# A change to a kernel

A Trainium2 kernel in raw Bass. Each change is traced through the code before it is run; then its result is given, and at the end why.

## The inputs

From the reference program:

~~~python
kernel_name = 'mk_early_fusion_d1_tok_img768_r4_316690'
~~~

The reference program's inputs, by name, type and shape:

~~~text
x: float32 [16, 3, 112, 112]
txt: float32 [16, 128, 192]
L0_tok_pl_w: float32 [192, 3, 16, 16]
L0_tok_pl_b: float32 [192]
L0_tok_pl_dw: float32 [192, 1, 3, 3]
L0_tok_pl_pw: float32 [192, 192, 1, 1]
L0_tok_pl_pwb: float32 [192]
L0_tok_pg_w1: float32 [192, 768, 1, 1]
L0_tok_pg_b1: float32 [192]
L0_tok_pg_dw: float32 [192, 1, 3, 3]
L0_tok_pg_pw: float32 [192, 192, 1, 1]
L0_tok_pg_pwb: float32 [192]
L0_tok_pg_w2: float32 [192, 192, 1, 1]
L0_tok_pg_b2: float32 [192]
L0_tok_alpha: float32 [1, 192, 1, 1]
L0_tok_f1_dw: float32 [192, 1, 3, 3]
L0_tok_f1_pw: float32 [192, 192, 1, 1]
L0_tok_f1_pwb: float32 [192]
L0_tok_f2_dw: float32 [192, 1, 3, 3]
L0_tok_f2_pw: float32 [192, 192, 1, 1]
L0_tok_f2_pwb: float32 [192]
L0_tok_f3_dw: float32 [192, 1, 3, 3]
L0_tok_f3_pw: float32 [192, 192, 1, 1]
L0_tok_f3_pwb: float32 [192]
L0_tok_ln_g: float32 [192]
L0_tok_ln_b: float32 [192]
L0_tok_cls: float32 [1, 1, 192]
L0_attn_w_qkv: float32 [192, 576]
L0_attn_b_qkv: float32 [576]
L0_attn_scale: float32 [12]
L0_attn_w_proj: float32 [192, 192]
L0_attn_b_proj: float32 [192]
L0_ffn_frac: float32 [2, 256]
L0_ffn_Wq: float32 [192, 192]
L0_ffn_bq: float32 [192]
L0_ffn_Wk: float32 [192, 192]
L0_ffn_bk: float32 [192]
L0_ffn_Wv: float32 [192, 192]
L0_ffn_bv: float32 [192]
L0_ffn_Wo: float32 [192, 192]
L0_ffn_bo: float32 [192]
L0_ffn_gamma: float32 []
L0_ffn_ln1_g: float32 [192]
L0_ffn_ln1_b: float32 [192]
L0_ffn_ln2_g: float32 [192]
L0_ffn_ln2_b: float32 [192]
L0_ffn_Wg: float32 [4, 192]
L0_ffn_bg: float32 [4]
L0_ffn_W1: float32 [4, 192, 768]
L0_ffn_b1: float32 [4, 768]
L0_ffn_W2: float32 [4, 768, 192]
L0_ffn_b2: float32 [4, 192]
~~~

## The kernel

This version passes the check below. Parts that the changes do not touch are left out, as marked.

~~~python
from contextlib import ExitStack
import numpy as np
import concourse.bass as bass
from concourse import mybir
F32 = mybir.dt.float32
BF16 = mybir.dt.bfloat16
F32R = mybir.dt.float32r
I32 = mybir.dt.int32
ALU = mybir.AluOpType
ACT = mybir.ActivationFunctionType
AX = mybir.AxisListType
B, D, HEADS, HD = 16, 192, 12, 16
HC = D // 2
HH = HEADS // 2
# ... lines 15 to 17 left out
NTXT = 128
NB = NI + 1
T = NTXT + NB
T2 = 2 * T
TP = NTXT + 64
# ... lines 23 to 35 left out
TERMS = 6
SROWS = TERMS * HD
XW = 3 * 128
XN = 2 * NTXT + 64 + NB
# ... lines 40 to 53 left out
CHAIN_STEPS = {"dve_tok": 15, "dve_front0": 19, "dve_front1": 10, "dve_norm1": 13, "dve_split": 8, "dve_max0": 8, "dve_max1": 8,
               "dve_out0": 1, "dve_out1": 1, "dve_x2": 27, "dve_moe": 16, "act_deviation": 2}
FILL = {
    "start": 4, "norm": 1, "query": 4, "key": 3, "value": 0, "kc": 2, "g": 2, "u": 1, "ss": 2,
# ... lines 58 to 60 left out
    "next query": 2,
}
FILL_A7 = {
    "start": 4, "norm": 4, "query": 4, "key": 0, "value": 0, "kc": 1, "g": 2, "u": 1, "ss": 2,
# ... lines 65 to 67 left out
    "next query": 2,
}
FILL_B7 = {
    "start": 0, "norm": 0, "query": 3, "key": 2, "value": 0, "kc": 0, "g": 0, "u": 0, "ss": 17,
# ... lines 72 to 74 left out
    "next query": 0,
}
WARM = {
    "norm": 4, "query": 9, "key": 6, "value": 0, "kc": 4, "g": 3, "u": 5, "ss": 4,
# ... lines 79 to 81 left out
    "next query": 9, "start": 0,
# ... lines 83 to 92 left out
def build(nc, a):
    ctx = ExitStack()
    with ctx:
# ... lines 96 to 113 left out
        masks = sb("masks", [128, T2], BF16)
# ... lines 115 to 132 left out
        kst = [sb(f"kst{s}", [128, HEADS, 2 * TP], BF16) for s in range(2)]
        va = [sb(f"va{s}", [128, 4, HEADS, VW]) for s in range(2)]
        PS = ctx.enter_context(nc.psum_tensor("PS", [128, 8, 512], F32))
        scr_q = [nc.dram_tensor(f"scr_q{s}", (2, 3, HD, HH * 2 * TP), BF16).ap() for s in range(2)]
        scr_k = [nc.dram_tensor(f"scr_k{s}", (2, 3, HD, HH * 2 * TP), BF16).ap() for s in range(2)]
# ... lines 138 to 141 left out
        with ExitStack() as tk:
# ... lines 143 to 146 left out
            masks_f = tsb("masks_f", [128, T2])
# ... lines 148 to 185 left out
            with nc.Block() as block:
# ... lines 187 to 271 left out
                def _(dve):
                    ch = Chain(dve, tdve, 0, 0)
                    for s in range(2):
                        nc.vector.memset(kst[s][SROWS:128, :, :], 1.0)
# ... lines 276 to 419 left out
        q32 = [sb(f"q32{s}", [HC, 2, 2, TP]) for s in range(2)]
        k32 = sb("k32", [HC, 2, 2, TP])
        rem = sb("rem", [HC, 2, 2, TP])
        qs = sb("qs", [HC, 2, 3, 2 * TP], BF16)
        ks = sb("ks", [HC, 2, 3, 2 * TP], BF16)
        qst = [sb(f"qst{s}", [128, HEADS, 2 * TP], BF16) for s in range(2)]
        mx = sb("mx", [128, 3, HEADS])
# ... lines 427 to 429 left out
        mrows = sb("mrows", [3 * HEADS, 2 * TP], BF16)
        probs = sb("probs", [128, PROB_UNITS, 3, T2])
# ... lines 432 to 446 left out
        flat_qst = qst[1][:].rearrange("p h j -> p (h j)").bitcast(F32)
        W1_PARTS = ((0, 0, 1536, flat_probs[:, 0:1536]), (0, 1536, 3072, flat_probs[:, 1536:3072]),
                    (1, 0, 2304, flat_qst[:, 0:2304]), (1, 2304, 3072, flat_probs[:, 3072:3840]))
        both = ("xn_ready xT_psum xT_ready q_psum q_f32 k_psum k_f32 v_psum v_ready q_split k_split "
                "q_stored k_stored q_stacked k_stacked s_psum s_used m_split mT_psum m_rows m_stacked e_psum e_done "
                "pv_psum o_ready oT_psum on_ready oc_psum oc_ready pr_psum pr_read res_ready").split()
        S = {(n, s): sem(f"{n}{s}") for n in both for s in range(2)}
# ... lines 454 to 460 left out
        def at(n, per, k):
            return n * per + k
        def chain(eng, name, r):
            return Chain(eng, S[name], CHAIN_STEPS[name], r)
        def text(t):
            return t[:, :, 0:2 * NTXT].rearrange("p h (b j) -> p h b j", b=2)
        def images(t, n=NB):
            return t[:, :, 2 * NTXT:XW].rearrange("p h (b j) -> p h b j", b=2)[:, :, :, 0:n]
# ... lines 469 to 539 left out
                elif not odd:
                    act.wait_ge(S["ct_psum"], at(m, 1, 1))
                    nc.scalar.copy(combT[:, 0:XN], PS[0:E, 4, 0:XN]).then_inc(S["ct_ready"], 1)
        class MoeDve(Moe):
            def expert(self, e):
                dve, m = self.eng, self.m
                if e == 0:
                    dve.wait_ge(S["comb_ready"], at(m, 1, 1))
                dve.wait_ge(S["h_used"], at(m, UNITS, FT * (e + 1)))
                for i in range(3):
                    ins = nc.vector.scalar_tensor_tensor(out=acc[:, i, :], in0=tile_psum((6, 7), i),
                                                         scalar=comb[:, i, e:e + 1], in1=(acc if e else x2)[:, i, :],
                                                         op0=ALU.mult, op1=ALU.add)
                ins.then_inc(S["y_used"], 1)
                dve.wait_ge(S["y_used"], at(m, E + 1, e + 1))
            def bias(self):
                dve, m = self.eng, self.m
                dve.wait_ge(S["bias_psum"], at(m, 1, 1))
                nc.vector.tensor_tensor(acc[:, 0:2, :], PS[:, 6, 0:2 * D].rearrange("p (i d) -> p i d", i=2), acc[:, 0:2, :],
                                        ALU.add)
                nc.vector.tensor_tensor(acc[:, 2, :], PS[:, 7, 0:D], acc[:, 2, :], ALU.add).then_inc(S["y_used"], 1)
                dve.wait_ge(S["y_used"], at(m, E + 1, E + 1))
            def step(self, u, odd):
                if u == UNITS and odd:
                    self.bias()
                elif u and u % FT == 0 and (odd or u == UNITS):
                    self.expert(u // FT - 1)
            def finish(self):
                dve, m = self.eng, self.m
                ch = chain(dve, "dve_moe", m)
                dve_moments(dve, ch, 1, acc)
                dve.wait_ge(S["stored"], at(m, 80, 1))
                ch.link(dve_scaled(1, acc, fin))
                ch.link(nc.vector.tensor_tensor(fin[:], fin[:], row(R_L2G, 3), ALU.mult))
                ch.link(nc.vector.tensor_tensor(fin[:], fin[:], row(R_L2B, 3), ALU.add))
                dve.wait_ge(S["fin_h1"], at(m, 1, 1))
                nc.vector.tensor_tensor(fin[:], fin[:], h1_fin[:], ALU.add).then_inc(S["fin_ready"], 1)
                ch.end()
        class NoMoe:
            def rest(self):
                pass
            def point(self, name, u=None):
                pass
            def finish(self):
                pass
        def pe_warm(n):
            for _ in range(n):
                nc.tensor.matmul(PS[:, 7, 0:T2], ident_bf[:], masks[:], start=True, stop=True)
        class WarmPe(NoMoe):
            def point(self, name, u=None):
                pe_warm(WARM[name] if u is None else WARM[name][u])
        def moe_of(cls, eng, m, fill):
            return NoMoe() if m is None else cls(eng, m, fill)
        def pe_turn_in(pe, s, r):
            pe.wait_ge(S["xn_ready", s], at(r, 1, 1))
            for h in range(2):
                for i in range(3):
                    ins = nc.tensor.transpose(PS[0:HC, front(s, r)[h], 128 * i:128 * i + 128], xn[s][:, i, HC * h:HC * h + HC],
                                              ident[:])
            ins.then_inc(S["xT_psum", s], 1)
        def pe_project(pe, banks, w, x, done):
            for m in range(2):
                for k in range(2):
                    ins = nc.tensor.matmul(PS[0:HC, banks[m], 0:XN], w_at[:, w, k, HC * m:HC * m + HC], x[:, k, 0:XN],
                                           start=(k == 0), stop=(k == 1))
            ins.then_inc(done, 1)
        def pe_tokens(banks, w, x, done):
            for i in range(3):
                for k in range(2):
                    ins = nc.tensor.matmul(tile_psum(banks, i), tile_cols(x, k, i), w_at[:, w, k, :],
                                           start=(k == 0), stop=(k == 1))
            ins.then_inc(done, 1)
        def pe_query(pe, s, r):
            pe.wait_ge(S["xT_ready", s], at(r, 1, 1))
            pe_project(pe, front(s, r), 4 * s, xT[s], S["q_psum", s])
        def pe_key(pe, s, r):
            if s:
                pe.wait_ge(S["xc_ready"], at(r, 1, 1))
            pe.wait_ge(S["q_f32", s], at(r, 1, 1))
            pe_project(pe, front(s, r), 4 * s + 1, xc if s else xT[0], S["k_psum", s])
# ... lines 620 to 654 stand in the diff
            plain_wait(pe)
            for i in range(3):
                src = mpart[:, i, :, :].rearrange("p c h -> p (c h)")
                ins = nc.tensor.transpose(PS[0:3 * HEADS, 3, 128 * i:128 * i + 128], src, ident[:])
            ins.then_inc(S["mT_psum", s], 1)
        def pe_exp_pass(pe, s, r, moe):
            pe.wait_ge(S["s_used", s], at(r, 3 * HH, 3 * HH))
            pe.wait_ge(S["m_stacked", s], at(r, 48, 48))
            for u in range(HH):
                pe_logits(pe, s, r, u, SROWS + 3, kst[s], qst[s], S["e_done", s], S["e_psum", s])
                moe.point(("exp", s), u)
                if u % 2 == 0 and u:
                    pe_values(pe, s, r, u // 2 - 1)
            pe_values(pe, s, r, HH // 2 - 1)
        def pe_values(pe, s, r, g):
            pe.wait_ge(S["e_done", s], at(r, 3 * HH, 6 * g + 6))
            if g:
                pe.wait_ge(S["o_ready", s], at(r, 3, g))
            for b in range(2):
                for i in range(2):
                    for q in range(4):
                        h = 4 * g + q
                        slot = h // 2 % PROB_UNITS
                        pr = probs[:, slot, h % 2, T * b:T * b + T] if i == 0 else \
                            probs[:, slot, 2, T * (h % 2):T * (h % 2) + T]
                        ins = nc.tensor.matmul(PS[32 * q:32 * q + VW, 3, T * b:T * b + T], va[s][:, 2 * i + b, h, :],
                                               pr, start=(i == 0), stop=(i == 1), skip_group_check=True)
            ins.then_inc(S["pv_psum", s], 1)
        def pe_out(pe, s, r, moe):
            pe.wait_ge(S["o_ready", s], at(r, 3, 3))
            for i in range(3):
                for g in range(3):
                    ins = nc.tensor.transpose(PS[:, i, 128 * g:128 * g + 128], osb[:, g, 128 * i:128 * i + 128], ident[:])
            ins.then_inc(S["oT_psum", s], 1)
            moe.point(("turn", s))
            pe.wait_ge(S["on_ready", s], at(r, 1, 1))
            for h in range(2):
                for i in range(3):
                    ins = nc.tensor.transpose(PS[0:HC, h, 128 * i:128 * i + 128], on[:, i, HC * h:HC * h + HC], ident[:])
            ins.then_inc(S["oc_psum", s], 1)
# ... lines 695 to 707 stand in the diff
            for h in range(2):
                for i in range(2):
                    for c in range(2):
                        half = slice(HC * h, HC * h + HC)
# ... lines 712 to 717 stand in the diff
                for c in range(2):
# ... lines 719 to 724 stand in the diff
                ins = nc.tensor.matmul(PS[0:HC, (2, 3)[h], 0:T2], same_head[:], rem[:, h, :, 0:T], start=True, stop=True)
            ins.then_inc(S["ss_psum"], 1)
        def pe_round(pe, a, b, nxt, m, fill):
            moe = WarmPe() if m is None else moe_of(MoePe, pe, m, fill)
            if m is not None:
                pe.wait_ge(S["w_split"], 1)
            moe.point("start")
# ... lines 732 to 754 stand in the diff
                pe_exp_pass(pe, 0, a, moe)
                moe.point(("out", 0))
                pe.wait_ge(S["e_done", 0], at(a, 3 * HH, 3 * HH))
            if b is not None:
                pe_max_pass(pe, 1, b, moe)
                moe.point(("split", 1))
                if a is not None:
                    pe.wait_ge(S["o_ready", 0], at(a, 3, 3))
                pe_max_rows(pe, 1, b)
                pe.wait_ge(S["m_rows", 1], at(b, 1, 1))
            if a is not None:
                pe_out(pe, 0, a, moe)
            moe.point(("rows", 1))
            if a is not None:
                pe.wait_ge(S["pr_read", 0], at(a, 1, 1))
            if b is not None:
                pe_exp_pass(pe, 1, b, moe)
                moe.point(("out", 1))
                pe.wait_ge(S["e_done", 1], at(b, 3 * HH, 3 * HH))
                pe_out(pe, 1, b, moe)
            if nxt is not None:
                pe_turn_in(pe, 0, nxt)
                moe.point("next turn")
                moe.point("next norm")
                pe_query(pe, 0, nxt)
                moe.point("next query")
                pe_key(pe, 0, nxt)
            moe.rest()
            if b is not None:
                pe.wait_ge(S["x2_ready"], at(b, 1, 1))
                for h in range(2):
                    for i in range(3):
                        ins = nc.tensor.transpose(PS[:, (2, 3)[h], 128 * i:128 * i + 128],
                                                  x2_wide[:, i, 128 * h:128 * h + 128], ident[:])
                ins.then_inc(S["x2T_psum"], 1)
            if nxt is not None:
                pe_value(pe, 0, nxt)
            if b is not None:
                pe.wait_ge(S["w_split"], 1)
                pe.wait_ge(S["x2T_lo"], at(b, 1, 1))
                for i in range(3):
                    o = 2 * E * i
                    for k, (x, plane) in enumerate(((x2T_hi, 0), (x2T_lo, 0), (x2T_hi, 1), (x2T_lo, 1))):
                        w = gate_b[:] if plane else gate_a[:].rearrange("p c e -> p (c e)")
                        ins = nc.tensor.matmul(PS[:, 2, o:o + (E if plane else 2 * E)], tile_cols(x, plane, i), w,
                                               start=(k == 0), stop=(k == 3), skip_group_check=True)
                ins.then_inc(S["gate_psum"], 1)
        def pe_first(pe):
            pe_warm(44)
            pe_turn_in(pe, 0, 0)
            pe_warm(4)
            pe_query(pe, 0, 0)
            pe_warm(9)
            pe_key(pe, 0, 0)
            pe_warm(7)
            pe_value(pe, 0, 0)
            pe_warm(56)
            pe_turn_in(pe, 0, 1)
            pe_warm(4)
            pe_query(pe, 0, 1)
            pe_warm(10)
            warm = WarmPe()
            pe.wait_ge(S["v_ready", 0], 1)
            pe_max_pass(pe, 0, 0, warm)
            pe_warm(15)
            pe_max_rows(pe, 0, 0)
            pe_key(pe, 0, 1)
            pe_warm(8)
            pe_exp_pass(pe, 0, 0, warm)
            pe.wait_ge(S["e_done", 0], 3 * HH)
            pe_warm(3)
            pe_out(pe, 0, 0, warm)
            pe_warm(4)
            pe.wait_ge(S["pr_read", 0], 1)
            pe_value(pe, 0, 1)
            pe_warm(14)
        def by_token(bank, half=slice(0, HC)):
            return (PS[half, bank, 0:2 * NTXT].rearrange("p (b j) -> p b j", b=2),
                    PS[half, bank, 2 * NTXT:XW].rearrange("p (b j) -> p b j", b=2)[:, :, 0:NB])
        def act_turn_in(act, s, r):
            act.wait_ge(S["xT_psum", s], at(r, 1, 1))
            first = front(s, r)[0]
            src = PS[0:HC, first:first + 2, 0:XW]
            nc.scalar.copy(xT[s][:], src).then_inc(S["xT_ready", s], 1)
        def act_query(act, s, r):
            act.wait_ge(S["q_psum", s], at(r, 1, 1))
            for h in range(2):
                for src, c in zip(by_token(front(s, r)[h]), (slice(0, NTXT), slice(NTXT, T))):
# ... lines 843 to 849 left out
        def act_key(act, s, r, before):
# ... lines 851 to 853 left out
            for h in range(2):
                for src, c in zip(by_token(front(s, r)[h]), (slice(0, NTXT), slice(NTXT, T))):
# ... lines 856 to 860 left out
        def act_max_rows(act, s, r):
            act.wait_ge(S["mT_psum", s], at(r, 1, 1))
            v = mrows[:].rearrange("p (b j) -> p b j", b=2)
            nc.scalar.copy(v[:, :, 0:NTXT], PS[0:3 * HEADS, 3, 0:256].rearrange("p (b j) -> p b j", b=2))
            nc.scalar.copy(v[:, :, NTXT:TP], PS[0:3 * HEADS, 3, 256:384].rearrange("p (b j) -> p b j", b=2))\
                .then_inc(S["m_rows", s], 1)
        def act_exp_pass(act, s, r, moe):
            for u in range(HH):
                if u == PROB_UNITS:
                    act.wait_ge(S["pv_psum", s], at(r, 3, 1))
                for bank in range(3):
                    act.wait_ge(S["e_psum", s], at(r, 3 * HH, 3 * u + bank + 1))
                    nc.scalar.activation(probs[:, u % PROB_UNITS, bank, :], PS[:, bank, 0:T2], ACT.Exp)\
# ... lines 874 to 877 left out
            act_values(act, s, r, HH // 2 - 1)
        def act_values(act, s, r, g):
            act.wait_ge(S["pv_psum", s], at(r, 3, g + 1))
            o = PS[:, 3, 0:T2].rearrange("p (b j) -> p b j", b=2)
            nc.scalar.copy(osb[:, g, 0:2 * NTXT].rearrange("p (b j) -> p b j", b=2), o[:, :, 0:NTXT])
            nc.scalar.copy(osb[:, g, 2 * NTXT:XW].rearrange("p (b j) -> p b j", b=2)[:, :, 0:NB], o[:, :, NTXT:T])\
# ... lines 884 to 889 left out
        def act_deviation(act, b, moe):
# ... lines 891 to 898 left out
            z = rem[:, :, :, 0:T]
            nc.scalar.activation(z, PS[0:HC, 2:4, 0:T2].rearrange("p h (b j) -> p h b j", b=2), ACT.Ln, bias=1e-18,
                                 scale=1.0 / (T - 1)).then_inc(S["ss_read"], 1)
# ... lines 902 to 906 left out
        def act_round(act, a, b, nxt, m, fill):
            moe = moe_of(MoeAct, act, m, fill)
            moe.point("start")
            if b is not None:
# ... lines 911 to 913 left out
                moe.point("query")
# ... lines 915 to 919 left out
            if a is not None:
                for u in range(HH):
# ... lines 922 to 927 left out
            if b is not None:
                for u in range(HH):
# ... lines 930 to 940 left out
            if nxt is not None:
# ... lines 942 to 945 left out
                moe.point("next query")
# ... lines 947 to 969 left out
            for i in range(3):
                ins = nc.vector.bn_stats(stat[:, n, i, :], x[:, i, :])
            ch.link(ins)
            plain_wait(dve)
            for i in range(3):
                ins = nc.vector.bn_aggr(mv[:, n, i, :], stat[:, n, i, :])
            ch.link(ins)
            ch.link(nc.vector.tensor_scalar(lsc[n][:, 0, :], mv[:, n, :, 1], EPS, None, ALU.add))
            root(ch, lsc[n][:])
        def dve_scaled(n, x, y):
            for i in range(3):
                ins = nc.vector.tensor_scalar(y[:, i, :], x[:, i, :], mv[:, n, i, 0:1], lsc[n][:, 2, i:i + 1],
                                              ALU.subtract, ALU.mult)
            return ins
        def dve_split(ch, x, parts, done):
            v = [parts[:, :, c].rearrange("p h (b j) -> p h b j", b=2)[:, :, :, 0:T] for c in range(3)]
            ch.link(nc.vector.tensor_copy(v[0], x[:, :, :, 0:T]))
            ch.link(nc.vector.tensor_tensor(rem[:, :, :, 0:T], x[:, :, :, 0:T], v[0], ALU.subtract))
            ch.link(nc.vector.tensor_copy(v[1], rem[:, :, :, 0:T]))
            nc.vector.tensor_tensor(v[2], rem[:, :, :, 0:T], v[1], ALU.subtract).then_inc(done, 1)
        def dve_value(dve, s, r):
            dve.wait_ge(S["v_psum", s], at(r, 1, 1))
            bv = R_FBV if s else R_BV
            bias = rows[:, bv:bv + 1, :].rearrange("p i (h d) -> p i h d", d=HD)
            nc.vector.tensor_tensor(va[s][:, 0:2, :, 0:HD], PS[:, front(s, r)[0], 0:2 * D].rearrange("p (i h d) -> p i h d", i=2, d=HD),
                                    bias.to_broadcast([128, 2, HEADS, HD]), ALU.add)
            for b in range(2):
                t = slice(64 * b, 64 * b + NB)
                ins = nc.vector.tensor_tensor(va[s][t, 2 + b, :, 0:HD],
                                              PS[t, front(s, r)[1], 0:D].rearrange("p (h d) -> p h d", d=HD),
                                              rows[t, bv, :].rearrange("p (h d) -> p h d", d=HD), ALU.add)
            ins.then_inc(S["v_ready", s], 1)
        def dve_front0(dve, r):
            ch = chain(dve, "dve_front0", r)
            if isinstance(r, int) and r == 1:
                dve.wait_ge(S["txt_early"], 64)
            else:
                dve.wait_ge(S["txt_in"], 64 if isinstance(r, int) and r == 0 else at(r, 64, 0))
            dve.wait_ge(S["img_in"], at(r, 2, 2))
            dve_moments(dve, ch, 0, h_in(r))
            dve_scaled(0, h_in(r), xn[0]).then_inc(S["xn_ready", 0], 1)
            def splits(before):
                dve.wait_ge(S["q_f32", 0], at(r, 1, 1))
                if before is not None:
                    dve.wait_ge(S["q_stored", 1], at(before, 16, 16))
                dve_split(ch, q32[0], qs, S["q_split", 0])
                dve.wait_ge(S["q_split", 0], at(r, 1, 1))
                dve.wait_ge(S["k_f32", 0], at(r, 1, 1))
                if before is not None:
                    dve.wait_ge(S["k_stored", 1], at(before, 16, 16))
                dve_split(ch, k32, ks, S["k_split", 0])
                ch.end()
            return splits
        def tok_norm(dve, lo, hi):
            ch = chain(dve, "dve_tok", 1 if lo else 0)
            for q in range(lo, hi):
                ins = nc.vector.bn_stats(tstat[:, q, :], img_tok[:, q, :])
            ch.link(ins)
            for q in range(lo, hi):
                ins = nc.vector.bn_aggr(tmv[:, q, :], tstat[:, q, :])
            ch.link(ins)
            sc = tsc[:, :, lo:hi]
            ch.link(nc.vector.tensor_scalar(sc[:, 0, :], tmv[:, lo:hi, 1], EPS, None, ALU.add))
            root(ch, sc)
            for q in range(lo, hi):
                ins = nc.vector.tensor_scalar(img_tok[:, q, :], img_tok[:, q, :], tmv[:, q, 0:1], tsc[:, 2, q:q + 1],
                                              ALU.subtract, ALU.mult)
            ch.link(ins)
            x = img_tok[:, lo:hi, :]
            if not lo:
                dve.wait_ge(S["ld_gain"], 16)
            ch.link(nc.vector.tensor_tensor(x, x, tok_gain[:, 0:1, :].to_broadcast([128, hi - lo, D]), ALU.mult))
            nc.vector.tensor_tensor(x, x, tok_gain[:, 1:2, :].to_broadcast([128, hi - lo, D]), ALU.add)\
                .then_inc(S["tok_ready"], 1)
            ch.end()
        def dve_norm1(dve, r):
            ch = chain(dve, "dve_norm1", r)
            dve.wait_ge(S["res_ready", 0], at(r, 1, 1))
            dve_moments(dve, ch, 2, h1)
            ch.end()
# ... lines 1050 to 1056 stand in the diff
            ch.link(nc.vector.tensor_reduce(xbar[:, 1], images(xT[1]), AX.X, ALU.add))
            ch.link(nc.vector.tensor_tensor(xbar[:, 0], xbar[:, 0], xbar[:, 1], ALU.add))
            ch.link(nc.vector.tensor_scalar(xbar[:, 0], xbar[:, 0], 1.0 / T, None, ALU.mult))
            mean = xbar[:, 0].unsqueeze(3)
            nc.vector.tensor_tensor(text(xc), text(xT[1]), mean.to_broadcast([HC, 2, 2, NTXT]), ALU.subtract)
# ... lines 1062 to 1067 stand in the diff
            if a is not None:
                dve.wait_ge(S["k_stored", 0], at(a, 16, 16))
            dve_split(ch, k32, ks, S["k_split", 1])
            moe.point("key")
# ... lines 1072 to 1087 stand in the diff
                ch.link(nc.vector.scalar_tensor_tensor(out=q32[1][:, :, :, 0:T], in0=q32[1][:, :, :, 0:T],
                                                       scalar=chan[:, C_GAMMA:C_GAMMA + 1], in1=rem[:, :, :, 0:T],
                                                       op0=ALU.mult, op1=ALU.mult))
                if a is not None:
                    dve.wait_ge(S["q_stored", 0], at(a, 16, 16))
# ... lines 1093 to 1106 stand in the diff
            for c in range(3):
                ch.link(nc.vector.tensor_copy(mbf[:], mneg[:]))
                ins = nc.vector.tensor_copy(mpart[:, :, c, :], mbf[:])
                if c < 2:
                    ch.link(ins)
                    ch.link(nc.vector.tensor_tensor(mneg[:], mneg[:], mbf[:], ALU.subtract))
            ins.then_inc(S["m_split", s], 1)
            ch.end()
        def dve_out(dve, s, r, moe):
            ch = chain(dve, f"dve_out{s}", r)
            dve.wait_ge(S["oT_psum", s], at(r, 1, 1))
            o = PS[:, 0:3, 0:384].rearrange("p i (h c) -> p i h c", c=32)
            ch.link(nc.vector.reciprocal(rs[:].unsqueeze(3), o[:, :, :, HD:HD + 1]))
            nc.vector.tensor_tensor(on[:].rearrange("p i (h d) -> p i h d", d=HD), o[:, :, :, 0:HD],
                                    rs[:].unsqueeze(3).to_broadcast([128, 3, HEADS, HD]), ALU.mult)\
                .then_inc(S["on_ready", s], 1)
            moe.point(("turn", s))
            moe.point(("back", s))
            dve.wait_ge(S["pr_psum", s], at(r, 1, 1))
            out, res, bo = (x2, xn[1], R_BO) if s else (h1, h_in(r), R_BP)
            if s == 0 and not (isinstance(r, int) and r == 0):
                dve.wait_ge(S["h1_kept"], at(r, 1, 0))
            for i, (lo, hi) in enumerate(((0, 2), (2, 3))):
                src = PS[:, (2, 3)[i], 0:(hi - lo) * D].rearrange("p (i d) -> p i d", d=D)
                ins = nc.vector.tensor_tensor(out[:, lo:hi, :], src, row(bo, hi - lo), ALU.add)
            ins.then_inc(S["pr_read", s], 1)
            dve.wait_ge(S["pr_read", s], at(r, 1, 1))
            nc.vector.tensor_tensor(out[:], out[:], res[:], ALU.add).then_inc(S["res_ready", s], 1)
            ch.end()
        def dve_gate(dve, b, ch):
            dve.wait_ge(S["gate_psum"], at(b, 1, 1))
            parts = PS[:, 2, 0:6 * E].rearrange("p (i c e) -> p i c e", c=2, e=E)
            ch.link(nc.vector.tensor_tensor(gl[:], parts[:, :, 0], bg[:].unsqueeze(1).to_broadcast([128, 3, E]), ALU.add))
            nc.vector.tensor_tensor(gl[:], parts[:, :, 1], gl[:], ALU.add).then_inc(S["gate_used"], 1)
            dve.wait_ge(S["gate_used"], at(b, 1, 1))
            ch.link(nc.vector.tensor_reduce(gs[:, :, 0], gl[:], AX.X, ALU.max))
            nc.vector.tensor_tensor(gl[:], gl[:], gs[:, :, 0:1].to_broadcast([128, 3, E]), ALU.subtract)\
                .then_inc(S["gl_ready"], 1)
            dve.wait_ge(S["ge_ready"], at(b, 1, 1))
            ch.link(nc.vector.tensor_reduce(gs[:, :, 0], gl[:], AX.X, ALU.add))
            ch.link(nc.vector.reciprocal(gs[:, :, 1], gs[:, :, 0]))
            ch.link(nc.vector.tensor_tensor(gl[:], gl[:], gs[:, :, 1:2].to_broadcast([128, 3, E]), ALU.mult))
            mine, other = gl[:].unsqueeze(3).to_broadcast([128, 3, E, E]), gl[:].unsqueeze(2).to_broadcast([128, 3, E, E])
            ch.link(nc.vector.tensor_tensor(cmp1[:], other, mine, ALU.is_gt))
            ch.link(nc.vector.tensor_tensor(cmp2[:], other, mine, ALU.is_equal))
            ch.link(nc.vector.tensor_tensor(cmp2[:], cmp2[:],
                                            lower[:].rearrange("p (i e) -> p i e", e=E).unsqueeze(1).to_broadcast([128, 3, E, E]),
                                            ALU.mult))
            ch.link(nc.vector.tensor_tensor(cmp1[:], cmp1[:], cmp2[:], ALU.add))
            ch.link(nc.vector.tensor_reduce(comb[:], cmp1[:], AX.X, ALU.add))
            ch.link(nc.vector.tensor_scalar(comb[:], comb[:], 1.5, None, ALU.is_lt))
            nc.vector.tensor_tensor(comb[:], comb[:], gl[:], ALU.mult).then_inc(S["comb_ready"], 1)
            ch.end()
        def dve_round(dve, a, b, nxt, m, fill):
            moe = moe_of(MoeDve, dve, m, fill)
# ... lines 1162 to 1175 stand in the diff
            if a is not None:
                moe.point(("rows", 0))
                for u in range(HH):
                    moe.point(("exp", 0), u)
                moe.point(("out", 0))
            if b is not None:
                dve_max_pass(dve, 1, b, moe)
                moe.point(("split", 1))
            if a is not None:
                dve_out(dve, 0, a, moe)
                norm1 = dve_norm1(dve, a)
            moe.point(("rows", 1))
            if b is not None:
                for u in range(HH):
                    moe.point(("exp", 1), u)
                moe.point(("out", 1))
            if nxt is not None:
                splits = dve_front0(dve, nxt)
            if b is not None:
                dve_out(dve, 1, b, moe)
                if nxt is not None:
                    moe.point("next turn")
                ch = chain(dve, "dve_x2", b)
                dve.wait_ge(S["res_ready", 1], at(b, 1, 1))
                dve_moments(dve, ch, 0, x2)
                ch.link(dve_scaled(0, x2, x2))
                ch.link(nc.vector.tensor_tensor(x2, x2, row(R_L1G, 3), ALU.mult))
                ch.link(nc.vector.tensor_tensor(x2_wide[:, :, D:D + DB], x2[:, :, 128:D], row(R_L1B, 3)[:, :, 128:D], ALU.add))
                nc.vector.tensor_tensor(x2, x2, row(R_L1B, 3), ALU.add).then_inc(S["x2_ready"], 1)
            if nxt is not None:
                moe.point("next norm")
            if a is not None:
                norm1()
            if nxt is not None:
                moe.point("next query")
                splits(b)
            moe.rest()
            if b is not None:
                dve.wait_ge(S["x2T_ready"], at(b, 1, 1))
                nc.vector.tensor_tensor(x2T_lo[:], PS[:, 2:4, 0:XW], x2T_hi[:], ALU.subtract).then_inc(S["x2T_lo"], 1)
            if nxt is not None:
                dve_value(dve, 0, nxt)
            if b is not None:
                dve_gate(dve, b, ch)
            if b is None and a is None:
                moe.finish()
        def dve_first(dve):
            none = NoMoe()
            tok_norm(dve, 0, 1)
            splits = dve_front0(dve, 0)
            tok_norm(dve, 1, PAIRS)
            splits(None)
            dve_value(dve, 0, 0)
            splits = dve_front0(dve, 1)
            dve_weights(dve)
            dve_max_pass(dve, 0, 0, none)
            dve.wait_ge(S["q_stored", 0], 16)
            dve.wait_ge(S["k_stored", 0], 16)
            splits(None)
            dve_out(dve, 0, 0, none)
            dve_norm1(dve, 0)()
            dve_value(dve, 0, 1)
        def image(pool, r):
            for b in range(2):
                t = slice(64 * b, 64 * b + NI)
                nc.gpsimd.tensor_copy(h_in(r)[t, 2, :], img_tok[t, r, :]).then_inc(S["img_in"], 1)
                pool.wait_ge(S["img_in"], at(r, 2, b + 1))
                plain_wait(pool)
        def act_weights(act):
            act.wait_ge(S["raw_in"], 16 * len(W1_PARTS))
            for rest, lo, hi, raw in W1_PARTS:
                nc.scalar.copy((w1_rest if rest else w1_hi)[:, lo:hi], raw).then_inc(S["w_cast"], 1)
        def dve_weights(dve):
            ch = chain(dve, "dve_split", 0)
            ch.link(nc.vector.tensor_copy(gate_a[:, 0, :], gate_w[:, 0, :]))
            ch.link(nc.vector.tensor_copy(gate_b[:], gate_w[:, 1, :]))
            ch.link(nc.vector.tensor_tensor(gate_a[:, 1, :], gate_w[:, 0, :], gate_a[:, 0, :], ALU.subtract))
            ch.link(nc.vector.tensor_tensor(gate_b[DB:128], gate_w[DB:128, 1, :], gate_b[DB:128], ALU.subtract))
            for n, (rest, lo, hi, raw) in enumerate(W1_PARTS):
                dve.wait_ge(S["w_cast"], n + 1)
# ... lines 1256 to 1283 left out
        def stack_store(sp, s, r, which):
# ... lines 1285 to 1288 left out
            sp.dma_start(scr.rearrange("h c d (g j) -> (d g) h c j", g=HH), x[:]).then_inc(S[f"{which}_stored", s], 16)
        def stack_load(sp, s, r, which):
            scr, st = (scr_q[s], qst[s]) if which == "q" else (scr_k[s], kst[s])
# ... lines 1292 to 1298 left out
        def stack_max(sp, s, r):
            sp.wait_ge(S["m_rows", s], at(r, 1, 1))
            for c in range(3):
                sp.dma_start(qst[s][SROWS + c:SROWS + c + 1, :, :], mrows[HEADS * c:HEADS * c + HEADS, :])\
                    .then_inc(S["m_stacked", s], 16)
        def store_pair(sp, m):
            sp.wait_ge(S["fin_ready"], at(m, 1, 1))
            out = a["out"][m]
            sp.dma_start(out[:, NB:T, :].rearrange("b t d -> t b d"), fin[:, 0:2, :]).then_inc(S["stored"], 16)
# ... lines 1308 to 1342 left out
        with nc.Block() as block:
# ... lines 1344 to 1368 left out
            def _(dve):
                nc.vector.memset(PS[:, 3, :], 0.0)
                for x in (qs, ks):
                    v = x[:].rearrange("p h c (b j) -> p (h c b) j", b=2)[:, :, T:TP]
# ... lines 1373 to 1378 left out
            def _(pool):
# ... lines 1380 to 1382 left out
                nc.gpsimd.memset(osb[:, :, 2 * NTXT:XW], 1.0)
# ... lines 1384 to 1402 left out
def _layout(i):
    f = {k: np.asarray(v) for k, v in i.items()}
    def halves(v):
        return np.reshape(v, (2, HC)).T
    def chunk(m, r=HC):
        return np.reshape(m, (-1, r, m.shape[-1])).transpose(1, 0, 2)
    turn = np.arange(D).reshape(2, HH, HD).transpose(0, 2, 1).reshape(-1)
    o = {}
    o["x_cols"] = chunk(f["x"].reshape(B, CIN, G7, PATCH, G7, PATCH).transpose(1, 3, 5, 0, 2, 4).reshape(-1, NPOS), 128)
    o["pl_cols"] = chunk(f["L0_tok_pl_w"].reshape(D, -1).T, 128)
# ... lines 1413 to 1429 left out
    pws = [f[f"L0_tok_{n}_pw"].reshape(D, D).T for n in ("pl", "pg", "f1", "f2", "f3")] + [f["L0_tok_pg_w2"].reshape(D, D).T]
    o["w_pw"] = np.stack([chunk(w) for w in pws], 1)
    wqkv = f["L0_attn_w_qkv"]
    ws = [wqkv[:, 0:D][:, turn], wqkv[:, D:2 * D][:, turn], wqkv[:, 2 * D:], f["L0_attn_w_proj"],
          f["L0_ffn_Wq"].T[:, turn], f["L0_ffn_Wk"].T[:, turn], f["L0_ffn_Wv"].T, f["L0_ffn_Wo"].T]
# ... lines 1435 to 1441 left out
    masks = np.zeros((128, T2), np.float32)
    for j in range(128):
        masks[j, [j, NTXT + j]] = BIG
    for b in range(2):
        for j in range(NI):
            masks[64 * b + j, [2 * NTXT + j, 2 * NTXT + NB + j]] = BIG
    o["masks"] = masks
    head = np.arange(HC) % HH
# ... lines 1450 to 1453 left out
    gate = f["L0_ffn_Wg"].T
    o["gate_w"] = np.stack([gate[:128], np.concatenate([gate[128:], gate[128:]])], 1)
    o["b1"] = f["L0_ffn_b1"].reshape(UNITS, 128).T
# ... lines 1457 to 1461 left out
    o["txt"] = f["txt"].reshape(PAIRS, 2, NTXT, D)
    return {k: np.ascontiguousarray(v) for k, v in o.items()}
def kernel(**inputs):
# ... lines 1465 to 1469 left out
    aps["out"] = nc.dram_tensor("out", (PAIRS, 2, T, D), F32, kind="ExternalOutput").ap()
    build(nc, aps)
    r = _run(nc, [{f"in_{k}": v for k, v in arrays.items()}], core_ids=[0])
    return r.results[0]["out"].reshape(B, T, D)
~~~

## The check

Each version is built for the chip and then run in the instruction-level simulator with its race detector on. The run must end, and the outputs must be finite and agree with the reference within bounds. A version can fail by a data race, a semaphore race, a deadlock, NaN or inf, wrong values, a read of memory that it has not written, or a refusal by the build. The simulator fills memory that was never written with NaN and refuses most reads of bytes that still belong to an earlier tile. The race detector takes semaphore waits and drains, with what follows from them, as order. Queue order serves between TensorE's matmuls and transposes, except in the row-tile case below; on another engine it does not order a compute instruction's write after an earlier compute instruction's read, whatever the distance. It also counts as data races, when nothing orders them, two engines on one PSUM bank and 32-partition quadrant, reads included; two matmuls from different row tiles of one tiling mode into one bank and quadrant; and two Pool instructions in which different Q7 cores both read or both write the same 16 partitions, the cores being counted from each operand's start partition. A wait on an engine's compute instruction covers its earlier compute instructions. Most reads of SBUF or PSUM bytes last written under another tensor's name are refused, padding included.

## Change 1, to the kernel above

~~~diff
--- before.py
+++ after.py
@@ -620,35 +620,39 @@
         def pe_value(pe, s, r):
             pe.wait_ge(S["k_f32", s], at(r, 1, 1))
             pe_tokens(front(s, r), 4 * s + 2, xT[s], S["v_psum", s])
-        def pe_logits(pe, s, r, u, rows_, still, move, read, filled):
+        def pe_logits(pe, s, r, u, rows_, still, move, read, filled, first=0):
             for bank in range(3):
                 if u:
                     pe.wait_ge(read, at(r, 3 * HH, 3 * u - 2 + bank))
                 if bank < 2:
                     h = 2 * u + bank
                     for b in range(2):
-                        ins = nc.tensor.matmul(PS[:, bank, T * b:T * b + T], still[0:rows_, h, TP * b:TP * b + NTXT],
+                        ins = nc.tensor.matmul(PS[:, first + bank, T * b:T * b + T], still[0:rows_, h, TP * b:TP * b + NTXT],
                                                move[0:rows_, h, TP * b:TP * b + T], start=(b == 0), stop=(s == 1),
                                                skip_group_check=True)
                 else:
                     for g in range(2):
                         for b in range(2):
-                            ins = nc.tensor.matmul(PS[64 * b:64 * b + 64, 2, T * g:T * g + T],
+                            ins = nc.tensor.matmul(PS[64 * b:64 * b + 64, first + 2, T * g:T * g + T],
                                                    still[0:rows_, 2 * u + g, TP * b + NTXT:TP * b + TP],
                                                    move[0:rows_, 2 * u + g, TP * b:TP * b + T], start=(g == 0),
                                                    stop=(s == 1),
                                                    skip_group_check=True)
                 if s == 0:
-                    own = PS[:, bank, 0:T2].rearrange("p (b j) -> p b j", b=2)
+                    own = PS[:, first + bank, 0:T2].rearrange("p (b j) -> p b j", b=2)
                     own, m = (own[:, :, 0:NTXT], masks[:, 0:2 * NTXT]) if bank < 2 else (own[:, :, NTXT:T], masks[:, 2 * NTXT:T2])
                     ins = nc.tensor.matmul(own, ident_bf[:], m.rearrange("p (b j) -> p b j", b=2), start=False, stop=True,
                                            skip_group_check=True)
                 ins.then_inc(filled, 1)
-        def pe_max_pass(pe, s, r, moe):
+        def pe_stacked(pe, s, r):
             pe.wait_ge(S["q_stacked", s], at(r, 16 * len(Q_RUNS), 16 * len(Q_RUNS)))
             pe.wait_ge(S["k_stacked", s], at(r, 16 * len(K_RUNS), 16 * len(K_RUNS)))
+        def pe_max_unit(pe, s, r, u, first=0):
+            pe_logits(pe, s, r, u, SROWS, qst[s], kst[s], S["s_used", s], S["s_psum", s], first)
+        def pe_max_pass(pe, s, r, moe):
+            pe_stacked(pe, s, r)
             for u in range(HH):
-                pe_logits(pe, s, r, u, SROWS, qst[s], kst[s], S["s_used", s], S["s_psum", s])
+                pe_max_unit(pe, s, r, u)
                 moe.point(("max", s), u)
         def pe_max_rows(pe, s, r):
             pe.wait_ge(S["m_split", s], at(r, 1, 1))
@@ -695,13 +699,14 @@
             moe.point(("back", s))
             pe.wait_ge(S["oc_ready", s], at(r, 1, 1))
             pe_tokens((2, 3), 4 * s + 3, oT, S["pr_psum", s])
-        def pe_deviation(pe, b, moe):
+        def pe_deviation(pe, b, moe, unit):
             for h in range(2):
                 for b_ in range(2):
                     o = D * b_ + HC * h
                     nc.tensor.transpose(PS[:, 0, o:o + HC], k32[:, h, b_, 0:NTXT], ident[0:HC, 0:HC])
                     ins = nc.tensor.transpose(PS[0:NB, 1, o:o + HC], k32[:, h, b_, NTXT:T], ident[0:HC, 0:HC])
             ins.then_inc(S["kc_psum"], 1)
+            unit(3)
             moe.point("kc")
             pe.wait_ge(S["kc_ready"], at(b, 1, 1))
             pe.wait_ge(S["v_ready", 1], at(b, 1, 1))
@@ -712,6 +717,7 @@
                         x = kct[0:NB, 2 + c, half] if i else kct[:, c, half]
                         ins = nc.tensor.matmul(PS[0:HC, 2 + c, half], x, x, start=(i == 0), stop=(i == 1))
             ins.then_inc(S["g_psum"], 1)
+            unit(4)
             moe.point("g")
             pe.wait_ge(S["g_ready"], at(b, 1, 1))
             for h in range(2):
@@ -719,6 +725,7 @@
                     ins = nc.tensor.matmul(PS[0:HC, h, T * c:T * c + T], gsb[:, 2 * c + h, :], q32[1][:, h, c, 0:T],
                                            start=True, stop=True)
             ins.then_inc(S["u_psum"], 1)
+            unit(5)
             moe.point("u")
             pe.wait_ge(S["prod_ready"], at(b, 1, 1))
             for h in range(2):
@@ -732,23 +739,33 @@
             if b is not None:
                 if m is not None:
                     pe.wait_ge(S["gate_used"], at(b, 1, 0))
+                beside = m is None
+                def unit(u):
+                    if beside:
+                        pe_max_unit(pe, 0, a, u, 4)
+                if beside:
+                    pe_stacked(pe, 0, a)
                 pe_turn_in(pe, 1, b)
+                unit(0)
                 moe.point("norm")
                 pe_query(pe, 1, b)
+                unit(1)
                 moe.point("query")
                 pe_key(pe, 1, b)
+                unit(2)
                 moe.point("key")
                 pe_value(pe, 1, b)
                 moe.point("value")
                 if a is not None:
                     pe.wait_ge(S["v_ready", 0], at(a, 1, 1))
-                pe_deviation(pe, b, moe)
+                pe_deviation(pe, b, moe, unit)
                 moe.point("ss")
                 pe.wait_ge(S["ss_read"], at(b, 1, 1))
             if a is not None:
                 if b is None:
                     pe.wait_ge(S["v_ready", 0], at(a, 1, 1))
-                pe_max_pass(pe, 0, a, moe)
+                if m is not None:
+                    pe_max_pass(pe, 0, a, moe)
                 moe.point(("split", 0))
                 pe_max_rows(pe, 0, a)
                 moe.point(("rows", 0))
@@ -1050,7 +1067,7 @@
             def scaled():
                 dve_scaled(2, h1, xn[1]).then_inc(S["xn_ready", 1], 1)
             return scaled
-        def dve_front1(dve, r, a, moe, last):
+        def dve_front1(dve, r, a, moe, last, units):
             ch = chain(dve, "dve_front1", r)
             dve.wait_ge(S["xT_ready", 1], at(r, 1, 1))
             nc.vector.tensor_reduce(xbar[:, 0], text(xT[1]), AX.X, ALU.add)
@@ -1062,6 +1079,8 @@
             nc.vector.tensor_tensor(images(xc, 64), images(xT[1], 64), mean.to_broadcast([HC, 2, 2, 64]),
                                     ALU.subtract).then_inc(S["xc_ready"], 1)
             last.finish()
+            for u in units[0:3]:
+                dve_max_unit(dve, 0, a, u, 4)
             moe.point("norm")
             moe.point("query")
             dve.wait_ge(S["k_f32", 1], at(r, 1, 1))
@@ -1072,16 +1091,22 @@
             dve_value(dve, 1, r)
             moe.point("value")
             moe.point("kc")
+            for u in units[3:4]:
+                dve_max_unit(dve, 0, a, u, 4)
             dve.wait_ge(S["g_psum"], at(r, 1, 1))
             for c in range(2):
                 ins = nc.vector.tensor_tensor(gsb[:, 2 * c:2 * c + 2, :], PS[0:HC, 2 + c, 0:D].rearrange("p (h c) -> p h c", h=2),
                                               same_head[:].unsqueeze(1).to_broadcast([HC, 2, HC]), ALU.mult)
             ins.then_inc(S["g_ready"], 1)
+            for u in units[4:5]:
+                dve_max_unit(dve, 0, a, u, 4)
             moe.point("g")
             dve.wait_ge(S["u_psum"], at(r, 1, 1))
             dve.wait_ge(S["k_split", 1], at(r, 1, 1))
             nc.vector.tensor_tensor(rem[:, :, :, 0:T], PS[0:HC, 0:2, 0:T2].rearrange("p h (b j) -> p h b j", b=2),
                                     q32[1][:, :, :, 0:T], ALU.mult).then_inc(S["prod_ready"], 1)
+            for u in units[5:6]:
+                dve_max_unit(dve, 0, a, u, 4)
             moe.point("u")
             def query(a):
                 dve.wait_ge(S["qf_ready"], at(r, 1, 1))
@@ -1093,14 +1118,18 @@
                 dve_split(ch, q32[1], qs, S["q_split", 1])
                 ch.end()
             return query
+        def dve_max_unit(dve, s, r, u, first=0):
+            for g in range(3):
+                dve.wait_ge(S["s_psum", s], at(r, 3 * HH, 3 * u + g + 1))
+                out = mx[:, 0:2, 2 * u + g] if g < 2 else mx[:, 2, 2 * u:2 * u + 2]
+                nc.vector.tensor_reduce(out, PS[:, first + g, 0:T2].rearrange("p (b j) -> p b j", b=2), AX.X, ALU.max)\
+                    .then_inc(S["s_used", s], 1)
         def dve_max_pass(dve, s, r, moe):
             for u in range(HH):
-                for g in range(3):
-                    dve.wait_ge(S["s_psum", s], at(r, 3 * HH, 3 * u + g + 1))
-                    out = mx[:, 0:2, 2 * u + g] if g < 2 else mx[:, 2, 2 * u:2 * u + 2]
-                    nc.vector.tensor_reduce(out, PS[:, g, 0:T2].rearrange("p (b j) -> p b j", b=2), AX.X, ALU.max)\
-                        .then_inc(S["s_used", s], 1)
+                dve_max_unit(dve, s, r, u)
                 moe.point(("max", s), u)
+            dve_max_split(dve, s, r)
+        def dve_max_split(dve, s, r):
             ch = chain(dve, f"dve_max{s}", r)
             dve.wait_ge(S["s_used", s], at(r, 3 * HH, 3 * HH))
             ch.link(nc.vector.tensor_scalar(mneg[:], mx[:], -1.0, None, ALU.mult))
@@ -1162,14 +1191,17 @@
             last = moe_of(MoeDve, dve, None if m is None or isinstance(m, int) and m == 0 else m - 1, fill)
             moe.point("start")
             if b is not None:
-                query = dve_front1(dve, b, a, moe, last)
+                query = dve_front1(dve, b, a, moe, last, tuple(range(HH)) if m is None else ())
                 if a is None:
                     query(a)
                 moe.point("ss")
             else:
                 last.finish()
             if a is not None:
-                dve_max_pass(dve, 0, a, moe)
+                if m is None:
+                    dve_max_split(dve, 0, a)
+                else:
+                    dve_max_pass(dve, 0, a, moe)
                 moe.point(("split", 0))
             if b is not None and a is not None:
                 query(a)
~~~

### Trace

1. The hunks in order.
- `pe_logits` gains `first=0`; its output banks become `first + bank`, the mask matmul included.
- `pe_max_pass` is split into `pe_stacked` (waits on q_stacked and k_stacked) and `pe_max_unit`.
- `pe_deviation` takes `unit` and calls units 3, 4 and 5 after kc, g and u.
- `pe_round`: when `m is None`, `pe_stacked(pe, 0, a)` and units 0 to 5 on banks 4, 5 and 6 run inside the stream-1 front, and the later `pe_max_pass(pe, 0, ...)` is skipped.
- `dve_front1` takes `units` and reduces units 0-2, 3, 4 and 5 from `first=4`.
- `dve_max_pass` is split into `dve_max_unit` and `dve_max_split`.
- `dve_round` passes the unit tuple and calls only `dve_max_split` when `m is None`.

2. Semaphore counts in the moved pass. Unit 0 increments `s_psum` three times with no wait. Unit 1 waits `s_used` at 3*1-2+bank = 1, 2, 3; unit 5 waits 13, 14, 15. VectorE waits `s_psum` at 3u+g+1: 1..3 for u=0, 16..18 for u=5. `dve_max_split` then waits 18. Each count is the old one, only the bank moves, and each unit is issued once: 0, 1, 2, 3, 4, 5. Reuse of bank 4 by unit 1 follows the reduce of unit 0. The counts close.

3. Can the two orders lock? PE issues turn-in, unit 0, query, unit 1, key, unit 2. VectorE gives `xc_ready` before it reduces units 0-2, so `pe_key`'s wait for `xc_ready` is met. Unit 1 needs only the reduces of unit 0. After unit 2 VectorE waits `k_f32`, which follows `pe_key`. Unit 3 follows the kc transposes; VectorE reaches it after `dve_value(dve, 1, r)`, and PE's wait on `v_ready` of stream 1 comes after issuing unit 3. Unit 4 follows `g_psum` and unit 5 follows `u_psum` on both sides. No cycle appears in the printed lines. The SP order behind `pe_stacked` is left out.

4. Operands. Partition rows, widths and dtypes of the matmuls do not change. Bank 6 is `first + 2`, so the last bank is 6, and the warm matmuls write bank 7. T2 columns fit the bank as before. VectorE reduces one PSUM input into `mx` in SBUF. `mx` of stream 0 is consumed by `dve_max_split` before stream 1's max pass. Legal.

5. Who else uses banks 4 to 6 at that time? With `m is None` no MoE stage runs on PE. The definition of `front` is left out, but its values for (0, 1) are constrained by `pe_first`. There the order is `pe_query(pe, 0, 1)`, then `pe_max_pass(pe, 0, 0, warm)` on banks 0-2, then `pe_max_rows(pe, 0, 0)` on bank 3, and only then `pe_key(pe, 0, 1)`, whose `q_f32` wait shows ScalarE has read the query. Between query and that wait, PE waits only `v_ready` 1, the stacked loads, `s_used` and `m_split`, none of which comes from the ScalarE read of the round-1 query. A `front(0, 1)` in banks 0-3 would be overwritten unordered in the passing code. `pe_warm(10)` after the query writes bank 7, which excludes 7 too. The two banks of `front(0, 1)` therefore lie in {4, 5, 6}, exactly the banks the moved units write.

6. Which `a` does the unit round have? `pe_first` prepares stream 0 of rounds 0 and 1: it completes stream 0 of round 0 through `pe_out` and ends at `pe_value(pe, 0, 1)`, `pe_warm(14)`. The next round, with no MoE yet, has b = 0 and a = 1. So the last contents of `front(0, 1)` are the value projection of a = 1, signalled by `v_psum`.

7. Who reads those values, and when? The last line of `dve_first` is `dve_value(dve, 0, 1)`: it waits `v_psum` and reads `PS[:, front(s, r)[0], 0:2 * D]`, then `PS[t, front(s, r)[1], 0:D]` for two halves, and only its last instruction does `then_inc(S["v_ready", s], 1)`. Question: does anything hold unit 0 until `v_ready` of stream 0 reaches 2?

8. PE's path from `pe_value(pe, 0, 1)` to unit 0: fourteen warm matmuls, `moe.point("start")` with WARM "start" 0, `pe_stacked`, then `pe_turn_in(pe, 1, 0)` with its `xn_ready` wait, then unit 0. `q_stacked` and `k_stacked` depend on `splits(None)`, which VectorE runs before `dve_out(dve, 0, 0, none)`. `xn_ready` of stream 1 is incremented by `dve_norm1(dve, 0)()`, which stands just before `dve_value(dve, 0, 1)`. Every wait thus covers VectorE work that precedes the value read; none covers the read itself.

9. The wait that guarded it before is `pe.wait_ge(S["v_ready", 0], at(a, 1, 1))`, placed after `pe_value(pe, 1, b)` and ahead of the old max pass. It still stands there, but units 0, 1 and 2 now come before it. Do units 1 and 2 suffer too? Unit 1 waits `s_used`, which VectorE increments after `dve_value` in its own order, so they are covered. Unit 0 has no wait at all when u = 0, for any of its three banks.

10. Consequence. Unit 0 writes banks 4, 5 and 6 over all 128 partitions, while VectorE may be reading the value projection in two of them. That is a write after read across two engines with nothing ordering it. The Trainium skill's PSUM page says a TensorE write and a VectorE read of one bank and quadrant at once collide, raise an error and return wrong data, with no stall by the hardware. Even when times happen not to meet, the detector needs a wait, and none exists.

11. Stream 1's own front: kc transposes write banks 0 and 1 before the `v_ready` 1 wait, and g writes 2 and 3 after it, so `front(1, 0)` sits away from 4-6. The later exp pass keeps banks 0-2 behind the `ss_read` wait. These add nothing.

12. Weighing: counts, operands and the issue cycle close. The only open access is unit 0 into the banks of `front(0, 1)` ahead of the `v_ready` wait. It is unordered on every schedule, so the race detector should report it first. Wrong values in `va[0]` would be a possible second effect. The residual doubt is the left-out definition of `front`. The forecast is a data race in PSUM.

Verdict before the run: it fails with a data race (chance of passing: 9 in 100).

### Result

The version failed with a data race.

~~~text
PsumBankConflict: PSUM bank conflict (core 0): PE WRITE(PS) and the earlier DVE READ(PS) both use PSUM bank 4, partitions 0-31, and nothing orders them: the earlier instruction is DVE instruction #298 and engine PE is only synchronized with DVE instructions through #297.
Prior Instruction I-10073 : DVE TensorTensor wait:S[v_psum0]>=2 out=[dt.float32@va0_set:[[816, 128], [17, 24], [1, 16]]] in=[dt.float32@PS_set+2048:[[4096, 128], [1, 384]], dt.float32@rows_set:[[1536, 128], [0, 2], [1, 192]]] op=AluOpType.add 
Current Instruction I-1675 :  PE Matmult out=[dt.float32@PS_set+2048:[[4096, 128], [1, 178]]] in=[dt.bfloat16@kst0_set:[[4608, 96], [1, 178]], dt.bfloat16@qst0_set:[[4608, 96], [1, 128]]] start_tensor_calc=True stop_tensor_calc=False tile_size=(128, 128) tile_position=(0, 0) 
~~~

## Trying a fix

Steps 7 to 10 found this fault: DVE #298 is `dve_value(dve, 0, 1)` reading bank 4 after `v_psum0` >= 2, and I-1675 is unit 0. PE is synchronized only through #297. The repair must put the `v_ready` 0 wait, count 2, before `unit(0)`; beside `pe_stacked` suffices.

~~~diff
--- before.py
+++ after.py
@@ -746,4 +746,5 @@
                 if beside:
                     pe_stacked(pe, 0, a)
+                    pe.wait_ge(S["v_ready", 0], at(a, 1, 1))
                 pe_turn_in(pe, 1, b)
                 unit(0)
~~~

The increment of `v_ready` 0 sits on the last value read, so the wait covers both of its banks before any unit writes them. That read needs only `v_psum`, which PE has already issued, so no cycle arises. `s_psum` and `s_used` counts stay unchanged. The remaining risk is a second conflict on banks 4 to 6 through the left-out `front` for stream 1, or in the left-out SP order; stream 1 likely uses banks 2 and 3. Chance of passing: 88 in 100.

The patched version passed the check.

The run confirms the missing order as the fault; the version was not run on a chip. The patch cures it, but adds more order than needed: the wait precedes `pe_turn_in(pe, 1, b)`, so those transposes lose their overlap with the value read. Directly before `unit(0)` would do. "needs only `v_psum`" omits that the read also follows `dve_norm1` in VectorE's queue. Stream 1's banks 2 and 3 were a guess at left-out lines, but the pass bears them out for round 0. Unit 0 on banks 4 to 6 and the warm matmuls of `moe.point("norm")` on bank 7 stand before PE's `xT_ready` wait, which alone shows that ScalarE has read the turn-in. The kc transposes on banks 0 and 1 stand before the wait for stream 1's value read. Only banks 2 and 3 remain.

## Why change 1 failed

The deciding rule comes from the message and the Trainium skill's PSUM page: a TensorE write and a VectorE read of one bank and quadrant must be ordered. Before the change, the `v_ready` wait preceded the whole max pass, which moreover used banks 0 to 2. By that page a chip that overlaps the two accesses returns wrong data and an error; not run.

The trace in hindsight. The forecast before the first run was right. Steps 8 and 9 decided it, and both hold.

Recounted: the `s_used` waits 1, 2, 3 for unit 1 and 13, 14, 15 for unit 5, and the `s_psum` waits 16 to 18 for u = 5, all hold.

Step 5 inferred `front(0, 1)` from the order of `pe_first`, the definition being left out; the message settles its first bank as 4. The other is 5, because `act_turn_in` reads both as `first:first + 2`. Step 11's "sits away from 4-6" for stream 1 is true, but it does not follow from the waits that the step names, which exclude only banks 0 and 1. What excludes 4 to 6 is that the patched version passed with unit 0 ahead of the `xT_ready` wait. The patched version passed, so the check found no further fault behind the first.

To carry over. When a matmul pass is moved earlier onto other PSUM banks, list the last access of each other engine to each new bank and find an order, by a wait that covers that access, before the first unit that writes the bank, whose loop may skip its own wait at u = 0.
